# A change to a kernel

A Trainium2 kernel in raw Bass. Each change is traced through the code before it is run; then its result is given, and at the end why.

## The inputs

From the reference program:

~~~python
kernel_name = 'mk_dlrm_tower_d1_rec_r8_f29b60'
~~~

The reference program's inputs, by name, type and shape:

~~~text
r_dense_features: float32 [2048, 128]
ids: int32 [2048, 26]
tbl_0: float32 [1000, 128]
tbl_1: float32 [125000, 128]
tbl_2: float32 [12500, 128]
tbl_3: float32 [1250, 128]
tbl_4: float32 [12500, 128]
tbl_5: float32 [1000, 128]
tbl_6: float32 [1250, 128]
tbl_7: float32 [1000, 128]
tbl_8: float32 [1000, 128]
tbl_9: float32 [1000, 128]
tbl_10: float32 [12500, 128]
tbl_11: float32 [1000, 128]
tbl_12: float32 [1250, 128]
tbl_13: float32 [1250, 128]
tbl_14: float32 [1250, 128]
tbl_15: float32 [1000, 128]
tbl_16: float32 [1000, 128]
tbl_17: float32 [12500, 128]
tbl_18: float32 [1250, 128]
tbl_19: float32 [1250, 128]
tbl_20: float32 [1000, 128]
tbl_21: float32 [1000, 128]
tbl_22: float32 [1250, 128]
tbl_23: float32 [1000, 128]
tbl_24: float32 [1250, 128]
tbl_25: float32 [12500, 128]
W_top1: float32 [607, 512]
b_top1: float32 [512]
W_top2: float32 [512, 256]
b_top2: float32 [256]
W_top3: float32 [256, 1]
~~~

## The kernel

This version passes the check below.

~~~python
from contextlib import ExitStack
import numpy as np
import concourse.bass as bass
from concourse import mybir
F32 = mybir.dt.float32
F32R = mybir.dt.float32r
F16 = mybir.dt.float16
I32 = mybir.dt.int32
ALU = mybir.AluOpType
ACT = mybir.ActivationFunctionType
P = 128
TABLES = 26
N = TABLES + 1
B = 2048
HOT_ROWS = 1000
HOT = 8
ROWS = [1000, 125000, 12500, 1250, 12500, 1000, 1250, 1000, 1000, 1000, 12500, 1000, 1250, 1250, 1250, 1000, 1000,
        12500, 1250, 1250, 1000, 1000, 1250, 1000, 1250, 12500]
HOT_TABLES = [f for f in range(TABLES) if ROWS[f] == HOT_ROWS][:HOT]
GATHERED_TABLES = [f for f in range(TABLES) if f not in HOT_TABLES]
GATHERED = len(GATHERED_TABLES)
FEATURES = [0] + [1 + f for f in GATHERED_TABLES + HOT_TABLES]
HOT_FEATURE = 1 + GATHERED
HOT_P = 125
HOT_STEPS = HOT_ROWS // HOT_P
HALF_STEPS = HOT_STEPS // 2
LOOKUPS = 2 * HOT
TILE_COUNT = B // P
GROUP = 256
GROUPS = B // GROUP
TILES = GROUP // P
SLOTS = 2 * TILES
HALF = N // 2
UNITS = HALF + 1
CHUNKS = 3
UNIT_P = UNITS * N // CHUNKS
H1, H2 = 512, 256
H1_CHUNKS, H2_CHUNKS = H1 // P, H2 // P
BLOCK = 4
BLOCK_COLS = BLOCK * N
TILE_BLOCKS = P // BLOCK
GROUP_BLOCKS = GROUP // BLOCK
BANK_BLOCKS = 512 // BLOCK_COLS
ROUND_BLOCKS = BANK_BLOCKS
TILE_ROUNDS = TILE_BLOCKS // ROUND_BLOCKS
ROUNDS = TILES * TILE_ROUNDS
PER_BANK = 4
TILE_BANKS = -(-HOT_FEATURE // PER_BANK)
TRANSPOSE_USES = TILES * TILE_BANKS
MLP_USES = H1_CHUNKS + H2_CHUNKS + 1
STEPS = [
    "B0 G0 Q0 G1 H0 G2 H1 Q1 H2 G3 H3 Q2 G4 H4 S0 Q3 W0 G5 H5 W1 M0 G6 W2 M1 G7 M2 Q4 M3 H6 M4 M5".split(),
    "G0 M6 H7 G1 Q0 H8 G2 H9 Q1 G3 H10 G4 H11 Q2 G5 H12 W3 Q3 G6 H13 W4 H14 G7 Q4 H15".split(),
]
LAST_STEPS = [
    "G0 G1 G2 G3 G4 G5 G6 G7 S0 M0 M1 M2 M3 Q0 M4 Q1 M5 Q2 M6 Q3 Q4".split(),
    "G0 G1 G2 G3 G4 G5 G6 G7".split(),
]
FIRST_STEPS = "H0 H1 H2 Q0 H3 H4 H5 Q1 H6 H7 H8 Q2 H9 H10 H11 Q3 H12 H13 Q4 H14 H15".split()
WIDE = 32
def dlrm_tower(nc, dense, ids, hot_ids, row_numbers, tables, w1_dense, w1_again, w1_units, b1, w2, b2, w3, identity, late_rows, bounce, y):
    ctx = ExitStack()
    with ctx:
        def sb(name, shape, dtype):
            return ctx.enter_context(nc.sbuf_tensor(name, shape, dtype))
        def ps(name, shape):
            return ctx.enter_context(nc.psum_tensor(name, shape, F32))
        def sem(name):
            return ctx.enter_context(nc.semaphore(name))
        identity_sb = sb("identity_sb", [P, P], F32)
        late_sb = sb("late_sb", [P, HALF], I32)
        w1d_sb = sb("w1d_sb", [P, H1], F32)
        w1u_hi = sb("w1u_hi", [UNIT_P, CHUNKS, H1], F32R)
        w1u_lo = sb("w1u_lo", [UNIT_P, CHUNKS, H1], F32R)
        w2_hi = sb("w2_hi", [P, H1_CHUNKS, H2], F32R)
        w2_lo = sb("w2_lo", [P, H1_CHUNKS, H2], F32R)
        w3_sb = sb("w3_sb", [P, H2_CHUNKS], F32)
        b1_sb = sb("b1_sb", [P, H1_CHUNKS], F32)
        b2_sb = sb("b2_sb", [P, H2_CHUNKS], F32)
        ids_sb = sb("ids_sb", [P, SLOTS, TABLES], I32)
        rows = sb("rows", [P, TILES, HOT_FEATURE, P], F32)
        hot_ids_sb = sb("hot_ids_sb", [P, B], F16)
        selector = sb("selector", [P, HOT], F16)
        row_numbers_sb = sb("row_numbers_sb", [HOT_P, HOT_STEPS], F32)
        table_hi = sb("table_hi", [HOT_P, HOT, HOT_STEPS, P], F32R)
        table_lo = sb("table_lo", [HOT_P, HOT, HOT_STEPS, P], F32R)
        one_hot = sb("one_hot", [HOT_P, 2, HALF_STEPS, GROUP], F32R)
        embed_t = sb("embed_t", [P, SLOTS, P, WIDE], F32)
        units = sb("units", [P, 2, UNITS, GROUP_BLOCKS], F32)
        packed_hi = sb("packed_hi", [UNIT_P, CHUNKS, GROUP], F32R)
        packed_lo = sb("packed_lo", [UNIT_P, CHUNKS, GROUP], F32R)
        hidden1_hi = sb("hidden1_hi", [P, H1_CHUNKS, GROUP], F32R)
        hidden1_lo = sb("hidden1_lo", [P, H1_CHUNKS, GROUP], F32R)
        scratch = sb("scratch", [P, 4, GROUP], F32)
        y_sb = sb("y_sb", [P, TILE_COUNT], F32)
        packed_raw = scratch[0:UNIT_P, 0:CHUNKS, :]
        hidden1_raw = scratch[:, 0:2, :]
        hidden2 = scratch[:, 2:4, :]
        y_rows = scratch[0:TILE_COUNT, 0, 0:P]
        raw_tables = []
        for k in range(HOT):
            place = embed_t[0:HOT_P, TILES:SLOTS].rearrange("p t b f -> p (t b f)")
            at = place[:, k * HOT_STEPS * P:(k + 1) * HOT_STEPS * P]
            raw_tables.append(at.rearrange("p (j d) -> p j d", d=P))
        landing = [scratch[:, 0:2, :].rearrange("p c b -> p (c b)"), scratch[:, 2:4, :].rearrange("p c b -> p (c b)"),
                   units[:, 1].rearrange("p k q -> p (k q)")[:, 0:H1]]
        w1a_sb = landing[2]
        transpose_ps = ps("transpose_ps", [P, 2, PER_BANK, P])
        gram_ps = ps("gram_ps", [P, 2, 512])
        hot_ids_ps = ps("hot_ids_ps", [P, 512])
        hot_ps = ps("hot_ps", [P, 512])
        mlp_ps = ps("mlp_ps", [P, 2, 512])
        weights_loaded = sem("weights_loaded")
        pieces_loaded = sem("pieces_loaded")
        const_loaded = sem("const_loaded")
        ids_loaded = [sem(f"ids_loaded{i}") for i in range(SLOTS)]
        gathered = [[sem(f"gathered{i}_{u}") for u in range(TILE_BANKS)] for i in range(TILES)]
        dense_loaded = [sem(f"dense_loaded{i}") for i in range(TILES)]
        raw_loaded = [sem(f"raw_loaded{k}") for k in range(HOT)]
        hi_split = sem("hi_split")
        lo_split = sem("lo_split")
        hot_ids_zeroed = sem("hot_ids_zeroed")
        hot_ids_loaded = sem("hot_ids_loaded")
        selector_ready = sem("selector_ready")
        hot_ids_ready = sem("hot_ids_ready")
        one_hot_ready = sem("one_hot_ready")
        hot_ready = sem("hot_ready")
        hot_copied = sem("hot_copied")
        padding_zeroed = sem("padding_zeroed")
        weights_hi = sem("weights_hi")
        weights_lo = sem("weights_lo")
        w1_summed = sem("w1_summed")
        gathers_begun = sem("gathers_begun")
        rounds_begun = sem("rounds_begun")
        transposed = sem("transposed")
        embed_copied = sem("embed_copied")
        gram_ready = sem("gram_ready")
        late_copied = sem("late_copied")
        early_copied = sem("early_copied")
        units_stored = sem("units_stored")
        units_packed = sem("units_packed")
        units_hi = sem("units_hi")
        units_lo = sem("units_lo")
        hidden1_split = sem("hidden1_split")
        mlp_ready = sem("mlp_ready")
        mlp_copied = sem("mlp_copied")
        y_stored = sem("y_stored")
        pieces = [(landing[c][0:UNIT_P], w1u_hi[:, c, :], w1u_lo[:, c, :]) for c in range(CHUNKS)]
        pieces.append((scratch[:, :, :], w2_hi[:, :, :], w2_lo[:, :, :]))
        def features(u):
            return range(PER_BANK * u, min(HOT_FEATURE, PER_BANK * (u + 1)))
        def gathers(u):
            return [f for f in features(u) if f > 0]
        def gram_slot(i):
            return gram_ps[:, i % 2, 0:BANK_BLOCKS * BLOCK_COLS].rearrange("p (q s m) -> p q s m", s=BLOCK, m=N)
        def unit_slot(buf, s, r, first, last):
            at = units[32 * s:32 * s + 32, buf, first:last, r * ROUND_BLOCKS:(r + 1) * ROUND_BLOCKS]
            return at.rearrange("p k q -> p q k")
        block = ctx.enter_context(nc.Block())
        @block.sync
        def _(sp):
            def load_ids(t, slot):
                sp.dma_start(ids_sb[:, slot, :], ids[bass.ds(t * P, P), :]).then_inc(ids_loaded[slot], 16)
            def load_dense(t, t2):
                sp.dma_start(rows[:, t2, 0, :], dense[bass.ds(t * P, P), :]).then_inc(dense_loaded[t2], 16)
            def load_hot_table(k):
                sp.dma_start(raw_tables[k], tables[HOT_TABLES[k]].rearrange("(p j) d -> p j d", p=HOT_P)).then_inc(
                    raw_loaded[k], 16)
            def pack(g, buf):
                sp.wait_ge(early_copied, ROUNDS * (g + 1))
                for s in range(BLOCK):
                    sp.dma_start(bounce.rearrange("(n k) (s q) -> s n k q", n=N, s=BLOCK)[s],
                                 units[32 * s:32 * s + N, buf, :, :]).then_inc(units_stored, 16)
                sp.wait_ge(units_stored, 16 * BLOCK * (g + 1))
                sp.dma_start(packed_raw, bounce.rearrange("(p c) b -> p c b", c=CHUNKS)).then_inc(units_packed, 16)
            def group(g, buf, loads=(True, True)):
                for t2 in range(TILES):
                    if loads[0]:
                        sp.wait_ge(transposed, TRANSPOSE_USES * g + TILE_BANKS * (t2 + 1))
                        load_dense(TILES * (g + 1) + t2, t2)
                    if loads[1]:
                        load_ids(TILES * (g + 2) + t2, buf * TILES + t2)
                pack(g, buf)
            load_ids(0, 0)
            sp.dma_start(identity_sb[:, :], identity).then_inc(const_loaded, 16)
            sp.dma_start(row_numbers_sb[:, :], row_numbers).then_inc(const_loaded, 16)
            load_hot_table(0)
            load_hot_table(1)
            for slot in range(1, SLOTS):
                load_ids(slot, slot)
            for t2 in range(TILES):
                load_dense(t2, t2)
            sp.dma_start(late_sb[:, :], late_rows).then_inc(const_loaded, 16)
            for k in range(2, HOT):
                load_hot_table(k)
            for c in range(CHUNKS):
                sp.dma_start(pieces[c][0], w1_units.rearrange("(p c) h -> c p h", c=CHUNKS)[c]).then_inc(pieces_loaded, 16)
            sp.dma_start(w1d_sb[:, :], w1_dense).then_inc(weights_loaded, 16)
            sp.dma_start(b1_sb[:, :], b1).then_inc(weights_loaded, 16)
            sp.dma_start(b2_sb[:, :], b2).then_inc(weights_loaded, 16)
            sp.dma_start(w3_sb[:, :], w3).then_inc(weights_loaded, 16)
            sp.wait_ge(weights_lo, CHUNKS)
            sp.dma_start(scratch[:, :, :], w2.rearrange("(c p) h -> p c h", p=P)).then_inc(weights_loaded, 16)
            sp.dma_start(w1a_sb, w1_again).then_inc(weights_loaded, 16)
            with sp.Fori(0, GROUPS // 2 - 1) as i:
                group(2 * i, 0)
                group(2 * i + 1, 1)
            group(GROUPS - 2, 0, loads=(True, False))
            group(GROUPS - 1, 1, loads=(False, False))
            sp.wait_ge(mlp_copied, MLP_USES * GROUPS + 2)
            sp.dma_start(y.rearrange("(t p) c -> t (p c)", p=P), y_rows).then_inc(y_stored, 16)
            sp.wait_ge(y_stored, 16)
        @block.gpsimd
        def _(pool):
            def gather(i, slot, first):
                t2 = slot % TILES
                pool.wait_ge(ids_loaded[slot], 16 * (i + 1))
                if not first:
                    pool.sem_inc(gathers_begun, 1)
                for u in range(TILE_BANKS):
                    if not first:
                        pool.wait_ge(transposed, TILE_BANKS * (SLOTS * i + slot - TILES) + u + 1)
                        pool.sem_inc(gathers_begun, 1)
                    for f in gathers(u):
                        table = GATHERED_TABLES[f - 1]
                        nc.gpsimd.indirect_dma_start(
                            rows[:, t2, f, :], None, tables[table],
                            bass.IndirectOffsetOnAxis(ids_sb[:, slot, table:table + 1], 0)).then_inc(gathered[t2][u], 16)
            pool.wait_ge(hot_ids_zeroed, 1)
            nc.gpsimd.dma_start(hot_ids_sb[0:HOT, :], hot_ids).then_inc(hot_ids_loaded, 16)
            for slot in range(SLOTS):
                gather(0, slot, slot < TILES)
            with pool.Fori(1, TILE_COUNT // SLOTS) as i:
                for slot in range(SLOTS):
                    gather(i, slot, False)
        def next_tile(g, buf, t2):
            return (g, buf, 1) if t2 == 0 else (g + 1, 1 - buf, 0)
        @block.scalar
        def _(act):
            def embed_copy(g, buf, t2, u):
                use = t2 * TILE_BANKS + u
                act.wait_ge(transposed, TRANSPOSE_USES * g + use + 1)
                f = features(u)
                out = embed_t[:, buf * TILES + t2, :, f[0]:f[-1] + 1].rearrange("p b n -> p n b")
                nc.scalar.copy(out, transpose_ps[:, use % 2, 0:len(f), :]).then_inc(embed_copied, 1)
            def mlp_copy(g, buf, m):
                act.wait_ge(mlp_ready, MLP_USES * g + m + 1)
                src = mlp_ps[:, m % 2, 0:GROUP]
                if m < H1_CHUNKS:
                    if m >= 2:
                        act.wait_ge(hidden1_split, H1_CHUNKS * g + m - 1)
                    nc.scalar.activation(hidden1_raw[:, m % 2, :], src, ACT.Relu, bias=b1_sb[:, m:m + 1])
                    nc.scalar.activation(hidden1_hi[:, m, :], src, ACT.Relu, bias=b1_sb[:, m:m + 1]).then_inc(mlp_copied, 1)
                elif m < H1_CHUNKS + H2_CHUNKS:
                    c = m - H1_CHUNKS
                    nc.scalar.activation(hidden2[:, c, :].rearrange("p (q s) -> p s q", s=BLOCK),
                                         src.rearrange("p (s q) -> p s q", s=BLOCK),
                                         ACT.Relu, bias=b2_sb[:, c:c + 1]).then_inc(mlp_copied, 1)
                else:
                    nc.scalar.copy(y_sb[:, bass.ds(g * TILES, TILES)], src[:, 0:TILES]).then_inc(mlp_copied, 1)
            def units_upper(g):
                act.wait_ge(units_packed, 16 * (g + 1))
                nc.scalar.copy(packed_hi[:, :, :], packed_raw).then_inc(units_hi, 1)
            def late_columns(g, buf, r):
                act.wait_ge(gram_ready, ROUNDS * g + r + 1)
                for s in range(BLOCK):
                    last = nc.scalar.copy(unit_slot(buf, s, r, 0, UNITS), gram_slot(r)[32 * s:32 * s + 32, :, s, HALF:N])
                last.then_inc(late_copied, 1)
            def hot_copy(g, k, buf):
                act.wait_ge(hot_ready, LOOKUPS * g + 2 * (k + 1))
                out = embed_t[:, buf * TILES:(buf + 1) * TILES, :, HOT_FEATURE + k]
                nc.scalar.copy(out, hot_ps[:, 0:GROUP].rearrange("p (t b) -> p t b", t=TILES)).then_inc(hot_copied, 1)
            def group(g, buf, steps, mlp_before=True):
                for t2 in range(TILES):
                    for step, n in [(x[0], int(x[1:])) for x in steps[t2]]:
                        if step == "G":
                            late_columns(g, buf, t2 * TILE_ROUNDS + n)
                        elif step == "Q":
                            embed_copy(*next_tile(g, buf, t2), n)
                        elif step == "H" and n % 2 == 1:
                            hot_copy(g + 1, n // 2, 1 - buf)
                        elif step == "S" and mlp_before:
                            units_upper(g - 1)
                        elif step == "M" and mlp_before:
                            mlp_copy(g - 1, 1 - buf, n)
                        elif step == "W" and not mlp_before and n < len(pieces):
                            weights_upper(n)
            act.sem_inc(mlp_copied, 1)
            def split_hi(k):
                act.wait_ge(raw_loaded[k], 16)
                nc.scalar.copy(table_hi[:, k], raw_tables[k]).then_inc(hi_split, 1)
            def weights_upper(n):
                if n < CHUNKS:
                    act.wait_ge(pieces_loaded, 16 * CHUNKS)
                else:
                    act.wait_ge(weights_loaded, 16 * 6)
                loaded, hi, _ = pieces[n]
                nc.scalar.copy(hi, loaded).then_inc(weights_hi, 1)
            split_hi(0)
            for step, n in [(x[0], int(x[1:])) for x in FIRST_STEPS]:
                if step == "H" and n % 2 == 0 and n // 2 + 1 < HOT:
                    split_hi(n // 2 + 1)
                elif step == "H" and n % 2 == 1:
                    hot_copy(0, n // 2, 0)
                elif step == "Q":
                    embed_copy(0, 0, 0, n)
            group(0, 0, STEPS, False)
            with act.Fori(0, GROUPS // 2 - 1) as i:
                group(2 * i + 1, 1, STEPS)
                group(2 * i + 2, 0, STEPS)
            group(GROUPS - 1, 1, LAST_STEPS)
            units_upper(GROUPS - 1)
            for m in range(MLP_USES):
                mlp_copy(GROUPS - 1, 1, m)
            act.wait_ge(mlp_ready, MLP_USES * GROUPS + 1)
            nc.scalar.copy(y_rows, mlp_ps[0:TILE_COUNT, 1, 0:P]).then_inc(mlp_copied, 1)
        @block.vector
        def _(dve):
            def early_columns(g, buf, r):
                dve.wait_ge(late_copied, ROUNDS * g + r + 1)
                dve.sem_inc(rounds_begun, 1)
                for s in range(BLOCK):
                    rows_taken = late_sb[32 * s:32 * s + 32, None, :].to_broadcast([32, BANK_BLOCKS, HALF])
                    last = nc.vector.copy_predicated(unit_slot(buf, s, r, 1, UNITS), rows_taken,
                                                     gram_slot(r)[32 * s:32 * s + 32, :, s, 0:HALF])
                last.then_inc(early_copied, 1)
            def make_one_hot(g, n, first=False):
                k, half = n // 2, n % 2
                if not first:
                    dve.wait_ge(hot_ready, LOOKUPS * g + n - 1)
                if half == 0:
                    dve.wait_ge(hot_ids_ready, HOT * g + k + 1)
                steps = slice(half * HALF_STEPS, (half + 1) * HALF_STEPS)
                ids_over = hot_ids_ps[0:HOT_P, None, 0:GROUP].to_broadcast([HOT_P, HALF_STEPS, GROUP])
                numbers_over = row_numbers_sb[:, steps, None].to_broadcast([HOT_P, HALF_STEPS, GROUP])
                nc.vector.tensor_tensor(one_hot[:, half], ids_over, numbers_over, ALU.is_equal).then_inc(one_hot_ready, 1)
            def lower(whole, hi, lo):
                return nc.vector.tensor_tensor(lo, whole, hi.bitcast(F32), ALU.subtract)
            def split_lo(k):
                dve.wait_ge(hi_split, k + 1)
                lower(raw_tables[k], table_hi[:, k], table_lo[:, k]).then_inc(lo_split, 1)
            def units_lower(g):
                dve.wait_ge(units_hi, g + 1)
                lower(packed_raw, packed_hi[:, :, :], packed_lo[:, :, :]).then_inc(units_lo, 1)
            def hidden1_lower(g, m):
                dve.wait_ge(mlp_copied, MLP_USES * g + m + 2)
                lower(hidden1_raw[:, m % 2, :], hidden1_hi[:, m, :], hidden1_lo[:, m, :]).then_inc(hidden1_split, 1)
            def group(g, buf, steps, mlp_before=True):
                for t2 in range(TILES):
                    for step, n in [(x[0], int(x[1:])) for x in steps[t2]]:
                        if step == "G":
                            early_columns(g, buf, t2 * TILE_ROUNDS + n)
                        elif step == "B":
                            make_one_hot(g + 1, 0)
                            make_one_hot(g + 1, 1)
                        elif step == "H" and n + 2 < LOOKUPS:
                            make_one_hot(g + 1, n + 2)
                        elif step == "S" and mlp_before:
                            units_lower(g - 1)
                        elif step == "M" and mlp_before and n < H1_CHUNKS:
                            hidden1_lower(g - 1, n)
                        elif step == "W" and not mlp_before and n < len(pieces):
                            dve.wait_ge(weights_hi, n + 1)
                            lower(*pieces[n]).then_inc(weights_lo, 1)
                        elif step == "W" and not mlp_before and n == len(pieces):
                            dve.wait_ge(weights_loaded, 16 * 6)
                            nc.vector.tensor_tensor(w1d_sb[:, :], w1d_sb[:, :], w1a_sb, ALU.add).then_inc(w1_summed, 1)
            nc.vector.memset(hot_ids_sb[:, :], 0.0).then_inc(hot_ids_zeroed, 1)
            dve.wait_ge(const_loaded, 16 * 3)
            nc.vector.tensor_copy(selector[:, :], identity_sb[:, 0:HOT]).then_inc(selector_ready, 1)
            make_one_hot(0, 0, first=True)
            split_lo(0)
            make_one_hot(0, 1, first=True)
            for step, n in [(x[0], int(x[1:])) for x in FIRST_STEPS]:
                if step == "H" and n % 2 == 0 and n // 2 + 1 < HOT:
                    split_lo(n // 2 + 1)
                if step == "H" and n + 2 < LOOKUPS:
                    make_one_hot(0, n + 2)
            dve.wait_ge(lo_split, HOT)
            for slot in range(SLOTS):
                last = nc.vector.memset(embed_t[:, slot, :, N:WIDE], 0.0)
            last.then_inc(padding_zeroed, 1)
            group(0, 0, STEPS, False)
            with dve.Fori(0, GROUPS // 2 - 1) as i:
                group(2 * i + 1, 1, STEPS)
                group(2 * i + 2, 0, STEPS)
            group(GROUPS - 1, 1, LAST_STEPS)
            units_lower(GROUPS - 1)
            for m in range(H1_CHUNKS):
                hidden1_lower(GROUPS - 1, m)
        @block.tensor
        def _(pe):
            def transposes(g, buf, t2, u, first=False):
                use = t2 * TILE_BANKS + u
                if u == 0:
                    pe.wait_ge(dense_loaded[t2], 16 * (g + 1))
                pe.wait_ge(gathered[t2][u], 16 * len(gathers(u)) * (g + 1))
                if not (first and use < 2):
                    pe.wait_ge(embed_copied, TRANSPOSE_USES * g + use - 1)
                for i, f in enumerate(features(u)):
                    last = nc.tensor.transpose(transpose_ps[:, use % 2, i, :], rows[:, t2, f, :], identity_sb[:, :])
                last.then_inc(transposed, 1)
            def broadcast_ids(g, k):
                nc.tensor.matmul(hot_ids_ps[0:HOT_P, 0:GROUP], selector[:, k:k + 1].to_broadcast([P, HOT_P]),
                                 hot_ids_sb[:, bass.ds(g * GROUP, GROUP)],
                                 start=True, stop=True).then_inc(hot_ids_ready, 1)
            def look_up(g, n, first=False):
                k, half = n // 2, n % 2
                pe.wait_ge(one_hot_ready, LOOKUPS * g + n + 1)
                if half == 0 and first:
                    pe.wait_ge(lo_split, k + 1)
                if half == 0 and not (first and k == 0):
                    pe.wait_ge(hot_copied, HOT * g + k)
                for j in range(HALF_STEPS):
                    step = half * HALF_STEPS + j
                    for table in (table_hi, table_lo):
                        last = nc.tensor.matmul(hot_ps[:, 0:GROUP], table[:, k, step, :], one_hot[:, half, j, :],
                                                start=(step == 0 and table is table_hi),
                                                stop=(step == HOT_STEPS - 1 and table is table_lo))
                last.then_inc(hot_ready, 1)
                if half == 0 and k + 1 < HOT:
                    pe.wait_ge(one_hot_ready, LOOKUPS * g + n + 2)
                    broadcast_ids(g, k + 1)
            def gram(g, buf, t2, n, first):
                r = t2 * TILE_ROUNDS + n
                if n == 0:
                    done = (t2 + 1) * TILE_BANKS
                    pe.wait_ge(embed_copied, TRANSPOSE_USES * g + done)
                    pe.wait_ge(hot_copied, HOT * (g + 1))
                if not (first and r < 2):
                    pe.wait_ge(early_copied, ROUNDS * g + r - 1)
                slot = buf * TILES + t2
                for i in range(ROUND_BLOCKS):
                    b = n * ROUND_BLOCKS + i
                    last = nc.tensor.matmul(gram_ps[:, r % 2, i * BLOCK_COLS:(i + 1) * BLOCK_COLS],
                                            embed_t[:, slot, b * BLOCK:(b + 1) * BLOCK, :],
                                            embed_t[:, slot, b * BLOCK:(b + 1) * BLOCK, 0:N],
                                            start=True, stop=True)
                last.then_inc(gram_ready, 1)
            def dense_columns(buf):
                whole = embed_t[:, buf * TILES:(buf + 1) * TILES, :, 0]
                return whole.rearrange("p t (q s) -> p s t q", s=BLOCK)
            def three_products(out, w, x, start, stop):
                nc.tensor.matmul(out, w[0], x[0], start=start, stop=False)
                nc.tensor.matmul(out, w[0], x[1], start=False, stop=False)
                return nc.tensor.matmul(out, w[1], x[0], start=False, stop=stop)
            def mlp(g, buf, m):
                out = mlp_ps[:, m % 2, 0:GROUP]
                need = H1_CHUNKS + H2_CHUNKS if m == H1_CHUNKS + H2_CHUNKS else max(m - 1, 0)
                pe.wait_ge(mlp_copied, MLP_USES * g + need + 1)
                if m < H1_CHUNKS:
                    h = slice(m * P, (m + 1) * P)
                    nc.tensor.matmul(out, w1d_sb[:, h], dense_columns(buf), start=True, stop=False)
                    if m == 0:
                        pe.wait_ge(units_lo, g + 1)
                    for c in range(CHUNKS):
                        last = three_products(out, (w1u_hi[:, c, h], w1u_lo[:, c, h]),
                                              (packed_hi[:, c, :], packed_lo[:, c, :]), False, c == CHUNKS - 1)
                elif m < H1_CHUNKS + H2_CHUNKS:
                    if m == H1_CHUNKS:
                        pe.wait_ge(hidden1_split, H1_CHUNKS * (g + 1))
                    h = slice((m - H1_CHUNKS) * P, (m - H1_CHUNKS + 1) * P)
                    for c in range(H1_CHUNKS):
                        last = three_products(out, (w2_hi[:, c, h], w2_lo[:, c, h]),
                                              (hidden1_hi[:, c, :], hidden1_lo[:, c, :]), c == 0, c == H1_CHUNKS - 1)
                else:
                    for t in range(TILES):
                        for c in range(H2_CHUNKS):
                            last = nc.tensor.matmul(out[:, t:t + 1], hidden2[:, c, t * P:(t + 1) * P], w3_sb[:, c:c + 1],
                                                    start=(c == 0), stop=(c == H2_CHUNKS - 1))
                last.then_inc(mlp_ready, 1)
            def group(g, buf, steps, first=False):
                for t2 in range(TILES):
                    for step, n in [(x[0], int(x[1:])) for x in steps[t2]]:
                        if step == "G":
                            gram(g, buf, t2, n, first)
                        elif step == "Q":
                            transposes(*next_tile(g, buf, t2), n)
                        elif step == "B":
                            broadcast_ids(g + 1, 0)
                        elif step == "H":
                            look_up(g + 1, n)
                        elif step == "M" and not first:
                            mlp(g - 1, 1 - buf, n)
            pe.wait_ge(const_loaded, 16 * 3)
            pe.wait_ge(selector_ready, 1)
            pe.wait_ge(hot_ids_loaded, 16)
            broadcast_ids(0, 0)
            for step, n in [(x[0], int(x[1:])) for x in FIRST_STEPS]:
                if step == "H":
                    look_up(0, n, first=True)
                else:
                    transposes(0, 0, 0, n, first=True)
            pe.wait_ge(padding_zeroed, 1)
            group(0, 0, STEPS, first=True)
            pe.wait_ge(w1_summed, 1)
            pe.wait_ge(weights_loaded, 16 * 6)
            pe.wait_ge(weights_lo, len(pieces))
            with pe.Fori(0, GROUPS // 2 - 1) as i:
                group(2 * i + 1, 1, STEPS)
                group(2 * i + 2, 0, STEPS)
            group(GROUPS - 1, 1, LAST_STEPS)
            for m in range(MLP_USES):
                mlp(GROUPS - 1, 1, m)
            pe.wait_ge(mlp_copied, MLP_USES * GROUPS + 1)
            nc.tensor.transpose(mlp_ps[0:TILE_COUNT, 1, 0:P], y_sb[:, :], identity_sb[:, :]).then_inc(mlp_ready, 1)
def unit_rows():
    def pair(i, j):
        i, j = min(i, j), max(i, j)
        return P + i * N - i * (i + 1) // 2 + (j - i - 1)
    seen, rows = set(), -np.ones((N, UNITS), int)
    for k in range(UNITS):
        for n in range(N):
            m = k - 1 if k and k <= n < k + HALF else HALF + k
            row = pair(FEATURES[n], FEATURES[m]) if n != m else -1
            if row not in seen | {-1}:
                seen.add(row)
                rows[n, k] = row
    assert len(seen) == N * (N - 1) // 2
    return rows.reshape(-1)
def by_partition(x):
    return np.ascontiguousarray(x.reshape(-1, P).T)
def kernel(**inputs):
    import concourse.bacc as bacc
    from concourse.bass_utils import run_bass_kernel_spmd
    a = {name: np.asarray(x) for name, x in inputs.items()}
    pairs = P + N * (N - 1) // 2
    w1 = a["W_top1"]
    where = unit_rows()
    w1_units = np.zeros((UNITS * N, H1), w1.dtype)
    w1_units[where >= 0] = w1[where[where >= 0]]
    late = np.zeros((BLOCK, 32, HALF), np.int32)
    for k in range(1, UNITS):
        late[:, k:k + HALF, k - 1] = 1
    given = {
        "dense": a["r_dense_features"], "ids": a["ids"], "hot_ids": np.ascontiguousarray(a["ids"].T[HOT_TABLES]),
        "row_numbers": np.arange(HOT_ROWS, dtype=np.float32).reshape(HOT_P, HOT_STEPS),
        **{f"table{f}": a[f"tbl_{f}"] for f in range(TABLES)},
        "w1_dense": np.ascontiguousarray(w1[0:P]), "w1_again": np.ascontiguousarray(w1[pairs:]), "w1_units": w1_units,
        "b1": by_partition(a["b_top1"]), "w2": a["W_top2"], "b2": by_partition(a["b_top2"]), "w3": by_partition(a["W_top3"]),
        "identity": np.eye(P, dtype=np.float32), "late_rows": late.reshape(P, HALF),
    }
    nc = bacc.Bacc("TRN2", target_bir_lowering=False, num_devices=1)
    aps = {n: nc.dram_tensor(n, x.shape, mybir.dt.from_np(x.dtype), kind="ExternalInput").ap() for n, x in given.items()}
    y = nc.dram_tensor("y", (B, 1), F32, kind="ExternalOutput").ap()
    bounce = nc.dram_tensor("bounce", (UNITS * N, GROUP), F32, kind="Internal").ap()
    tables = [aps.pop(f"table{f}") for f in range(TABLES)]
    dlrm_tower(nc, tables=tables, bounce=bounce, y=y, **aps)
    result = run_bass_kernel_spmd(nc, [given], core_ids=[0])
    return result.results[0]["y"]
~~~

## The check

Each version is built for the chip and then run in the instruction-level simulator with its race detector on. The run must end, and the outputs must be finite and agree with the reference within bounds. A version can fail by a data race, a semaphore race, a deadlock, NaN or inf, wrong values, a read of memory that it has not written, or a refusal by the build. The simulator fills memory that was never written with NaN and refuses most reads of bytes that still belong to an earlier tile.

## Change 1, to the kernel above

~~~diff
--- before.py
+++ after.py
@@ -49,12 +49,12 @@
 TRANSPOSE_USES = TILES * TILE_BANKS
 MLP_USES = H1_CHUNKS + H2_CHUNKS + 1
 STEPS = [
-    "B0 G0 Q0 G1 H0 G2 H1 Q1 H2 G3 H3 Q2 G4 H4 S0 Q3 W0 G5 H5 W1 M0 G6 W2 M1 G7 M2 Q4 M3 H6 M4 M5".split(),
-    "G0 M6 H7 G1 Q0 H8 G2 H9 Q1 G3 H10 G4 H11 Q2 G5 H12 W3 Q3 G6 H13 W4 H14 G7 Q4 H15".split(),
+    "B0 G0 Q0 G1 H0 G2 Q1 H1 G3 Q2 H2 G4 H3 Q3 G5 H4 S0 W0 Q4 G6 H5 M0 W1 G7 M1 H6 W2 M2 M3 H7".split(),
+    "G0 M4 G1 M5 Q0 G2 H8 M6 G3 H9 Q1 G4 H10 W5 Q2 H11 G5 H12 Q3 G6 H13 W3 Q4 H14 H15 G7 W4".split(),
 ]
 LAST_STEPS = [
-    "G0 G1 G2 G3 G4 G5 G6 G7 S0 M0 M1 M2 M3 Q0 M4 Q1 M5 Q2 M6 Q3 Q4".split(),
-    "G0 G1 G2 G3 G4 G5 G6 G7".split(),
+    "G0 Q0 G1 Q1 G2 Q2 G3 Q3 G4 Q4 G5 G6 G7".split(),
+    "G0 G1 S0 G2 G3 G4 G5 G6 G7 M0 M1 M2 M3 M4 M5 M6".split(),
 ]
 FIRST_STEPS = "H0 H1 H2 Q0 H3 H4 H5 Q1 H6 H7 H8 Q2 H9 H10 H11 Q3 H12 H13 Q4 H14 H15".split()
 WIDE = 32
@@ -95,6 +95,7 @@
         y_sb = sb("y_sb", [P, TILE_COUNT], F32)
         packed_raw = scratch[0:UNIT_P, 0:CHUNKS, :]
         hidden1_raw = scratch[:, 0:2, :]
+        last_packed_raw = rows[0:UNIT_P, 0, 0:2 * CHUNKS, :].rearrange("p (c x) d -> p c (x d)", c=CHUNKS)
         hidden2 = scratch[:, 2:4, :]
         y_rows = scratch[0:TILE_COUNT, 0, 0:P]
         raw_tables = []
@@ -113,6 +114,7 @@
         weights_loaded = sem("weights_loaded")
         pieces_loaded = sem("pieces_loaded")
         const_loaded = sem("const_loaded")
+        late_loaded = sem("late_loaded")
         ids_loaded = [sem(f"ids_loaded{i}") for i in range(SLOTS)]
         gathered = [[sem(f"gathered{i}_{u}") for u in range(TILE_BANKS)] for i in range(TILES)]
         dense_loaded = [sem(f"dense_loaded{i}") for i in range(TILES)]
@@ -166,21 +168,25 @@
             def load_hot_table(k):
                 sp.dma_start(raw_tables[k], tables[HOT_TABLES[k]].rearrange("(p j) d -> p j d", p=HOT_P)).then_inc(
                     raw_loaded[k], 16)
-            def pack(g, buf):
+            def pack(g, buf, landing):
                 sp.wait_ge(early_copied, ROUNDS * (g + 1))
                 for s in range(BLOCK):
                     sp.dma_start(bounce.rearrange("(n k) (s q) -> s n k q", n=N, s=BLOCK)[s],
                                  units[32 * s:32 * s + N, buf, :, :]).then_inc(units_stored, 16)
                 sp.wait_ge(units_stored, 16 * BLOCK * (g + 1))
-                sp.dma_start(packed_raw, bounce.rearrange("(p c) b -> p c b", c=CHUNKS)).then_inc(units_packed, 16)
-            def group(g, buf, loads=(True, True)):
+                sp.dma_start(landing, bounce.rearrange("(p c) b -> p c b", c=CHUNKS)).then_inc(units_packed, 16)
+            def group(g, buf, loads=(True, True), last_weights=False, landing=packed_raw):
                 for t2 in range(TILES):
                     if loads[0]:
                         sp.wait_ge(transposed, TRANSPOSE_USES * g + TILE_BANKS * (t2 + 1))
                         load_dense(TILES * (g + 1) + t2, t2)
                     if loads[1]:
                         load_ids(TILES * (g + 2) + t2, buf * TILES + t2)
-                pack(g, buf)
+                if last_weights:
+                    sp.wait_ge(weights_lo, CHUNKS)
+                    sp.dma_start(scratch[:, :, :], w2.rearrange("(c p) h -> p c h", p=P)).then_inc(weights_loaded, 16)
+                    sp.dma_start(w1a_sb, w1_again).then_inc(weights_loaded, 16)
+                pack(g, buf, landing)
             load_ids(0, 0)
             sp.dma_start(identity_sb[:, :], identity).then_inc(const_loaded, 16)
             sp.dma_start(row_numbers_sb[:, :], row_numbers).then_inc(const_loaded, 16)
@@ -190,7 +196,7 @@
                 load_ids(slot, slot)
             for t2 in range(TILES):
                 load_dense(t2, t2)
-            sp.dma_start(late_sb[:, :], late_rows).then_inc(const_loaded, 16)
+            sp.dma_start(late_sb[:, :], late_rows).then_inc(late_loaded, 16)
             for k in range(2, HOT):
                 load_hot_table(k)
             for c in range(CHUNKS):
@@ -199,14 +205,14 @@
             sp.dma_start(b1_sb[:, :], b1).then_inc(weights_loaded, 16)
             sp.dma_start(b2_sb[:, :], b2).then_inc(weights_loaded, 16)
             sp.dma_start(w3_sb[:, :], w3).then_inc(weights_loaded, 16)
-            sp.wait_ge(weights_lo, CHUNKS)
-            sp.dma_start(scratch[:, :, :], w2.rearrange("(c p) h -> p c h", p=P)).then_inc(weights_loaded, 16)
-            sp.dma_start(w1a_sb, w1_again).then_inc(weights_loaded, 16)
-            with sp.Fori(0, GROUPS // 2 - 1) as i:
+            group(0, 0, last_weights=True)
+            group(1, 1)
+            with sp.Fori(1, GROUPS // 2 - 1) as i:
                 group(2 * i, 0)
                 group(2 * i + 1, 1)
             group(GROUPS - 2, 0, loads=(True, False))
-            group(GROUPS - 1, 1, loads=(False, False))
+            sp.wait_ge(units_packed, 16 * (GROUPS - 1))
+            group(GROUPS - 1, 1, loads=(False, False), landing=last_packed_raw)
             sp.wait_ge(mlp_copied, MLP_USES * GROUPS + 2)
             sp.dma_start(y.rearrange("(t p) c -> t (p c)", p=P), y_rows).then_inc(y_stored, 16)
             sp.wait_ge(y_stored, 16)
@@ -258,9 +264,9 @@
                                          ACT.Relu, bias=b2_sb[:, c:c + 1]).then_inc(mlp_copied, 1)
                 else:
                     nc.scalar.copy(y_sb[:, bass.ds(g * TILES, TILES)], src[:, 0:TILES]).then_inc(mlp_copied, 1)
-            def units_upper(g):
+            def units_upper(g, landing=packed_raw):
                 act.wait_ge(units_packed, 16 * (g + 1))
-                nc.scalar.copy(packed_hi[:, :, :], packed_raw).then_inc(units_hi, 1)
+                nc.scalar.copy(packed_hi[:, :, :], landing).then_inc(units_hi, 1)
             def late_columns(g, buf, r):
                 act.wait_ge(gram_ready, ROUNDS * g + r + 1)
                 for s in range(BLOCK):
@@ -309,7 +315,7 @@
                 group(2 * i + 1, 1, STEPS)
                 group(2 * i + 2, 0, STEPS)
             group(GROUPS - 1, 1, LAST_STEPS)
-            units_upper(GROUPS - 1)
+            units_upper(GROUPS - 1, last_packed_raw)
             for m in range(MLP_USES):
                 mlp_copy(GROUPS - 1, 1, m)
             act.wait_ge(mlp_ready, MLP_USES * GROUPS + 1)
@@ -324,6 +330,8 @@
                     last = nc.vector.copy_predicated(unit_slot(buf, s, r, 1, UNITS), rows_taken,
                                                      gram_slot(r)[32 * s:32 * s + 32, :, s, 0:HALF])
                 last.then_inc(early_copied, 1)
+            def zero_padding(first_slot):
+                nc.vector.memset(embed_t[:, first_slot:first_slot + 2, :, N:WIDE], 0.0).then_inc(padding_zeroed, 1)
             def make_one_hot(g, n, first=False):
                 k, half = n // 2, n % 2
                 if not first:
@@ -339,9 +347,9 @@
             def split_lo(k):
                 dve.wait_ge(hi_split, k + 1)
                 lower(raw_tables[k], table_hi[:, k], table_lo[:, k]).then_inc(lo_split, 1)
-            def units_lower(g):
+            def units_lower(g, landing=packed_raw):
                 dve.wait_ge(units_hi, g + 1)
-                lower(packed_raw, packed_hi[:, :, :], packed_lo[:, :, :]).then_inc(units_lo, 1)
+                lower(landing, packed_hi[:, :, :], packed_lo[:, :, :]).then_inc(units_lo, 1)
             def hidden1_lower(g, m):
                 dve.wait_ge(mlp_copied, MLP_USES * g + m + 2)
                 lower(hidden1_raw[:, m % 2, :], hidden1_hi[:, m, :], hidden1_lo[:, m, :]).then_inc(hidden1_split, 1)
@@ -365,8 +373,12 @@
                         elif step == "W" and not mlp_before and n == len(pieces):
                             dve.wait_ge(weights_loaded, 16 * 6)
                             nc.vector.tensor_tensor(w1d_sb[:, :], w1d_sb[:, :], w1a_sb, ALU.add).then_inc(w1_summed, 1)
+                        elif step == "W" and not mlp_before:
+                            dve.wait_ge(lo_split, HOT)
+                            zero_padding(TILES)
             nc.vector.memset(hot_ids_sb[:, :], 0.0).then_inc(hot_ids_zeroed, 1)
-            dve.wait_ge(const_loaded, 16 * 3)
+            zero_padding(0)
+            dve.wait_ge(const_loaded, 16 * 2)
             nc.vector.tensor_copy(selector[:, :], identity_sb[:, 0:HOT]).then_inc(selector_ready, 1)
             make_one_hot(0, 0, first=True)
             split_lo(0)
@@ -376,16 +388,13 @@
                     split_lo(n // 2 + 1)
                 if step == "H" and n + 2 < LOOKUPS:
                     make_one_hot(0, n + 2)
-            dve.wait_ge(lo_split, HOT)
-            for slot in range(SLOTS):
-                last = nc.vector.memset(embed_t[:, slot, :, N:WIDE], 0.0)
-            last.then_inc(padding_zeroed, 1)
+            dve.wait_ge(late_loaded, 16)
             group(0, 0, STEPS, False)
             with dve.Fori(0, GROUPS // 2 - 1) as i:
                 group(2 * i + 1, 1, STEPS)
                 group(2 * i + 2, 0, STEPS)
             group(GROUPS - 1, 1, LAST_STEPS)
-            units_lower(GROUPS - 1)
+            units_lower(GROUPS - 1, last_packed_raw)
             for m in range(H1_CHUNKS):
                 hidden1_lower(GROUPS - 1, m)
         @block.tensor
@@ -482,7 +491,7 @@
                             look_up(g + 1, n)
                         elif step == "M" and not first:
                             mlp(g - 1, 1 - buf, n)
-            pe.wait_ge(const_loaded, 16 * 3)
+            pe.wait_ge(const_loaded, 16 * 2)
             pe.wait_ge(selector_ready, 1)
             pe.wait_ge(hot_ids_loaded, 16)
             broadcast_ids(0, 0)
@@ -495,6 +504,7 @@
             group(0, 0, STEPS, first=True)
             pe.wait_ge(w1_summed, 1)
             pe.wait_ge(weights_loaded, 16 * 6)
+            pe.wait_ge(padding_zeroed, 2)
             pe.wait_ge(weights_lo, len(pieces))
             with pe.Fori(0, GROUPS // 2 - 1) as i:
                 group(2 * i + 1, 1, STEPS)
~~~

### Trace

1. Hunks in order.
 - STEPS and LAST_STEPS: reordered on PE, ACT and DVE, with a new token W5.
 - `last_packed_raw`: a view of `rows`, tile slot 0, features 0 to 5.
 - `late_loaded`: a new semaphore, and `late_sb` leaves `const_loaded`.
 - `pack` and `group` on SP: a `landing` parameter and `last_weights`. The `w2` and `w1_again` loads move into group 0, group 1 is peeled, and the loop becomes `Fori(1, 3)`.
 - SP: a new `units_packed` wait before the last group.
 - `units_upper` and `units_lower`: a `landing` parameter.
 - DVE: `zero_padding`, called once at the start and once at W5. The four-memset block and its `lo_split` wait go.
 - `const_loaded` waits drop to 32, and PE gains `padding_zeroed` >= 2.

2. Are the step lists complete? Tile 0 has G0-G7, Q0-Q4, H0-H7, M0-M3, W0-W2, B0 and S0. LAST_STEPS has Q0-Q4 and G0-G7 in tile 0, then G0-G7, S0 and M0-M6 in tile 1. Nothing is missing or doubled, and numbers ascend except W5.

3. Can the order deadlock? PE, ACT and DVE walk one list, so each wait must point to an equal or earlier step.
 - H: `look_up(n)` needs `one_hot_ready` n+1, made at H(n-2), or at B for n below 2. `broadcast_ids(k+1)` needs one_hot n+1, made at H(n-1). DVE's one-hot n+2 needs `hot_ready` n+1, given at the same H.
 - G0 of tile 1 needs `embed_copied` 10g+10, so Q4 of tile 0, which is earlier. G0 of tile 0 in the next group needs Q4 and H15 of tile 1, both earlier.
 - M4 on PE needs four `hidden1_split`, from M3 in tile 0. M6 needs M5's copy, earlier on ACT. M0 needs `units_lo`, from S0.
 No backward edge appears among the three engines.

4. Does SP join a cycle in group 0? SP waits `transposed` 5 and 10, given by the first Qs and by Q4 of tile 0, then `weights_lo` >= 3, given at W2 of tile 0. Only then come the `w2` and `w1_again` loads. Their consumers, W3 on ACT and W4 on DVE, sit in tile 1. Tile 1's Q0 needs `dense_loaded[0]` at 32, which SP issued before the `weights_lo` wait. W0 needs `pieces_loaded` 48, issued before group 0. No cycle.

5. Is `scratch` safe in group 0? The `w2` load overwrites landing 0 and 1 after `weights_lo` 3, which follows both the ACT and DVE reads. `pack(0)` then writes `packed_raw` after `early_copied` 16. DVE's W3 subtraction precedes tile 1's G7 on DVE, and ACT's copy precedes it through `weights_hi`. The increment of round 15 closes it.

6. `w1a_sb` lies in `units[:, 1]`. W4 now follows G7, so could group 1's `late_columns` overwrite it first? ACT needs `gram_ready` of round 16, and PE issues that only after `pe.wait_ge(w1_summed, 1)`. That line holds it back.

7. Steady `pack(g)` writes `packed_raw` over hidden1_raw and hidden2 of g-1. Middle trip g=3: M6 of group 2 stands before G3 of tile 1, so PE finishes reading `hidden2` before gram round 15. That reaches SP through gram_ready, late_copied and early_copied 64. DVE's last read of `hidden1_raw` is M3 in tile 0. The Trainium skill's tensor engine page says matmuls complete in program order, so the gram increment covers M6.

8. Are the dense columns of g-1 still intact at M0-M3? They read column 0 of the other buffer's slots. Tile 0's Q writes slot `buf*2+1`, and its H writes columns 19 and up. Tile 1's Q0 reuses the other buffer, and its transpose is issued by PE after M3. Intact.

9. Padding. Slots 0 and 1 are cleared at the start; raw tables occupy `TILES:SLOTS` only, 2*128*32 = 8192 = 8*8*128 elements, so no overlap. Slots 2 and 3 wait for W5, with `lo_split` 8. Could `embed_copy` or `hot_copy` for group 1 overwrite raw tables before that? Both follow PE work behind the first look-up's `lo_split` wait for k=7, so all subtractions are over. Could W5 clash with those copies? It writes columns 27-31 and they write 0-26: disjoint bytes. Group 0 grams use slots 0 and 1 after `padding_zeroed` 1; group 1 reads slots 2 and 3 behind `padding_zeroed` 2. Both increments come from DVE in order. W5 falls through `n < 4` and `n == 4` into the new branch, only in group 0, and ACT skips it.

10. `const_loaded` now has exactly two DMAs, identity and row numbers, so 32 means both landed. `late_sb` is read only by DVE's `copy_predicated`, in `group(0, ...)`, after `late_loaded` 16.

11. `last_packed_raw`: UNIT_P = 14*27/3 = 126; six features of 128 give 768 = 3*256, and the `(c x) d -> c (x d)` view merges contiguously. The DMA source is [126, 3, 256], the same. It is fp32 SBUF, legal for the ACT copy and the DVE subtraction. Who else touches those bytes? Gathers end with tile 15 and dense loads with group 6's call. The last reader is PE's transpose of (7, t2=0), in group 6's tile 1. `pack(7)` waits `early_copied` 128, after group 7's grams. Readers wait `units_packed` 128 and `units_hi` 8 under the same view.

12. The last group: `scratch` now holds group 6's data until M6 after G7, while `pack(7)` may already run. Its landing is `rows`, so they do not meet. `bounce` is rewritten only after `units_packed` 112. `units[:, 1]` was drained by pack(5), seen by ACT at S0 of group 6. `packed_hi` is rewritten for group 7 after ACT's mlp copies of group 6. `packed_lo` follows `hidden1_lower(6, 3)`, whose wait of 47 includes M3's copy.

13. SP's loop covers groups 2 to 5; with 0 and 1 before and 6 and 7 after, each packs once. Dense loads reach tiles 14 and 15, and ids loads reach tile 15 in group 5. `units_stored` stays 64 per group, in full.

14. No fault remains. The riskiest new access is the write of `last_packed_raw` over gathered rows; `sp.wait_ge(early_copied, ROUNDS * (g + 1))` orders it behind the last transposes, and the rows landing keeps it off group 6's `scratch`. The forecast is a pass.

Verdict before the run: it passes the check (chance of passing: 90 in 100).

### Result

The version passed the check.

## Why change 1 passed

A near version failed with a data race:

~~~text
RaceCondition: Single-core race (core 0)
WRITE(bounce) without proper synchronization with prior op READ(bounce) that updates units_packed to 112, but this WRITE only waited on units_packed >= 96. Both are SDMA packets (numbered per (queue, engine) ring, over the whole run, in the order their producers registered them): prior is packets on HWDGE queue of SP (qSPDynamicHW) engines 0,1,2,3,4,5,6,7,8,9,10,11,12,13 (#86 on engine 0); current is packets on HWDGE queue of SP (qSPDynamicHW) engines 0,1,2,3,4,5,6,7,8 (#87 on engine 0): the two DMAs spray these bytes over their engines differently (or the simulator does not know which engine  [cut]
[cut]
~~~

From that version to this one:

~~~diff
--- before.py
+++ after.py
@@ -55,5 +55,5 @@
 LAST_STEPS = [
     "G0 Q0 G1 Q1 G2 Q2 G3 Q3 G4 Q4 G5 G6 G7".split(),
-    "G0 G1 G2 G3 G4 G5 G6 G7 S0 M0 M1 M2 M3 M4 M5 M6".split(),
+    "G0 G1 S0 G2 G3 G4 G5 G6 G7 M0 M1 M2 M3 M4 M5 M6".split(),
 ]
 FIRST_STEPS = "H0 H1 H2 Q0 H3 H4 H5 Q1 H6 H7 H8 Q2 H9 H10 H11 Q3 H12 H13 Q4 H14 H15".split()
@@ -176,5 +176,5 @@
                 sp.wait_ge(units_stored, 16 * BLOCK * (g + 1))
                 sp.dma_start(landing, bounce.rearrange("(p c) b -> p c b", c=CHUNKS)).then_inc(units_packed, 16)
-            def group(g, buf, loads=(True, True), landing=packed_raw):
+            def group(g, buf, loads=(True, True), last_weights=False, landing=packed_raw):
                 for t2 in range(TILES):
                     if loads[0]:
@@ -183,4 +183,8 @@
                     if loads[1]:
                         load_ids(TILES * (g + 2) + t2, buf * TILES + t2)
+                if last_weights:
+                    sp.wait_ge(weights_lo, CHUNKS)
+                    sp.dma_start(scratch[:, :, :], w2.rearrange("(c p) h -> p c h", p=P)).then_inc(weights_loaded, 16)
+                    sp.dma_start(w1a_sb, w1_again).then_inc(weights_loaded, 16)
                 pack(g, buf, landing)
             load_ids(0, 0)
@@ -202,11 +206,11 @@
             sp.dma_start(b2_sb[:, :], b2).then_inc(weights_loaded, 16)
             sp.dma_start(w3_sb[:, :], w3).then_inc(weights_loaded, 16)
-            sp.wait_ge(weights_lo, CHUNKS)
-            sp.dma_start(scratch[:, :, :], w2.rearrange("(c p) h -> p c h", p=P)).then_inc(weights_loaded, 16)
-            sp.dma_start(w1a_sb, w1_again).then_inc(weights_loaded, 16)
-            with sp.Fori(0, GROUPS // 2 - 1) as i:
+            group(0, 0, last_weights=True)
+            group(1, 1)
+            with sp.Fori(1, GROUPS // 2 - 1) as i:
                 group(2 * i, 0)
                 group(2 * i + 1, 1)
             group(GROUPS - 2, 0, loads=(True, False))
+            sp.wait_ge(units_packed, 16 * (GROUPS - 1))
             group(GROUPS - 1, 1, loads=(False, False), landing=last_packed_raw)
             sp.wait_ge(mlp_copied, MLP_USES * GROUPS + 2)
~~~

The weakest place is the single DRAM buffer `bounce`. `pack(7)` rewrites it, and the read that `pack(6)` issued must have finished first. That read raises `units_packed` to 112.

In the other groups the order is indirect. ACT meets S0 (`act.wait_ge(units_packed, 16 * (g + 1))`, called with g-1) before some of the group's late columns, so SP's `early_copied` wait in `pack` carries it.

The near version put S0 after the last G7 of `LAST_STEPS`. `early_copied` at 128 then carried only group 6's S0, a wait of 16*6 = 96. The message prints this: "updates units_packed to 112, but this WRITE only waited on units_packed >= 96".

This version adds `sp.wait_ge(units_packed, 16 * (GROUPS - 1))`, which is 112, on the queue that issues the write. It also moves S0 to follow G1, so rounds G2 to G7 of that tile carry the wait again. By the code either line appears to close the race; each alone is not run. The passing kernel was protected by S0 standing in tile 0 of `LAST_STEPS`.

The deciding rule is on the skill's DMA page: nothing orders DMAs across the 16 engines and a shared queue is no substitute for a wait, so a dependent DMA needs the earlier one's completion semaphore. The message reports these two DMAs on one queue because they "spray these bytes over their engines differently".

On a chip. No chip run of this version is shown, and a pass in the simulator leaves that open.

The trace in hindsight. The forecast was right. Step 12 decided it with "`bounce` is rewritten only after `units_packed` 112". That is true, but it quotes no line; the direct one is `sp.wait_ge(units_packed, 16 * (GROUPS - 1))`, beside the moved S0. Step 14 ranked the `rows` landing as the riskiest access, while the near run broke at `bounce`.

Step 10 is false in "read only by DVE's `copy_predicated`, in `group(0, ...)`": `early_columns` reads `late_sb` in all eight groups, and `group(0, ...)` holds just the first reads. The conclusion stands, since `late_loaded` is awaited before that.

The recounts 47, 112, 128 and 8192 hold. The pass settles, in the simulator, the doubts over the new landing, the padding and the moved weight loads. No step rested on left-out lines.

To carry over. When a step that carries a wait is moved later in one engine's list, check which other engine relied on that wait through a later semaphore. Here that was SP's rewrite of a shared DRAM buffer, which needs the earlier read's full completion count.
